# A change to a kernel

A Trainium2 kernel in raw Bass. Each change is traced through the code before it is run; then its result is given, and at the end why.

## The inputs

From the reference program:

~~~python
kernel_name = 'mk_gps_d2_gnn_r16_f355c3'
~~~

The reference program's inputs, by name, type and shape:

~~~text
x: float32 [625, 768]
src: int32 [10000]
dst: int32 [10000]
edge_type_3: int32 [10000]
node_type_3: int32 [625]
L0_gnn_node_emb: float32 [3, 128]
L0_gnn_w_rel1: float32 [3, 896, 896]
L0_gnn_w_root1: float32 [896, 896]
L0_gnn_b1: float32 [896]
L0_gnn_w_rel2: float32 [3, 896, 768]
L0_gnn_w_root2: float32 [896, 768]
L0_gnn_b2: float32 [768]
L0_gnn_w_rel3: float32 [3, 768, 768]
L0_gnn_w_root3: float32 [768, 768]
L0_gnn_b3: float32 [768]
L0_mix_W_qkv: float32 [768, 2304]
L0_mix_b_qkv: float32 [2304]
L0_mix_W_proj: float32 [768, 768]
L0_mix_b_proj: float32 [768]
L0_mix_random_features: float32 [256, 64]
L0_ffn_w_fc: float32 [192, 768]
L0_ffn_b_fc: float32 [192]
L0_ffn_w_proj: float32 [768, 192]
L0_ffn_b_proj: float32 [768]
L0_ffn_alpha_e: float32 [3]
L0_ffn_alpha_r: float32 [3]
L1_gnn_W: float32 [768, 768]
L1_gnn_b: float32 [768]
L1_mix_W_qkv: float32 [768, 2304]
L1_mix_W_proj: float32 [768, 768]
L1_mix_b_proj: float32 [768]
L1_mix_gamma: float32 [768]
L1_mix_beta: float32 [768]
L1_mix_random_features: float32 [256, 64]
L1_ffn_Wg_s: float32 [1, 768, 1536]
L1_ffn_Wu_s: float32 [1, 768, 1536]
L1_ffn_Wd_s: float32 [1, 1536, 768]
L1_ffn_Wg_r: float32 [8, 768, 1536]
L1_ffn_Wu_r: float32 [8, 768, 1536]
L1_ffn_Wd_r: float32 [8, 1536, 768]
L1_ffn_W_router: float32 [768, 8]
L1_ffn_expert_bias: float32 [8]
~~~

## The kernel

This version passes the check below. Parts that the changes do not touch are left out, as marked.

~~~python
from contextlib import ExitStack
import numpy as np
import concourse.bass as bass
from concourse import mybir
F32 = mybir.dt.float32
F32R = mybir.dt.float32r
BF16 = mybir.dt.bfloat16
F16 = mybir.dt.float16
I32 = mybir.dt.int32
U32 = mybir.dt.uint32
ALU = mybir.AluOpType
ACT = mybir.ActivationFunctionType
AX = mybir.AxisListType
P = 128
NODES = 625
TT = (NODES + P - 1) // P
TS = [min(P, NODES - P * t) for t in range(TT)]
ROWS = [(t, 0, P) for t in range(TT - 1)] + [(TT - 1, 0, 112), (TT - 1, 112, TS[TT - 1])]
HN = 314
NT = 2 * HN
# ... lines 21 to 25 left out
EDGES = 10000
EP = 125
ET = EDGES // EP
RELS = 3
# ... lines 30 to 36 left out
EXPERTS = 8
# ... lines 38 to 40 left out
RING_SLOTS = 2
def weight_view(w):
    return w.rearrange("(k p) n -> p k n", p=P)
class Ring:
    def __init__(self, k):
        self.raw = k.sb("ring_raw", [P, RING_SLOTS, WE_GNN], F32)
# ... lines 47 to 56 left out
        self.ring, self.chunks, self.base = ring, chunks, len(ring.parts)
# ... lines 58 to 66 left out
def load_chunk(sp, st, n):
# ... lines 68 to 71 left out
    dst = ring.raw[:, g % RING_SLOTS, 0:kt * cols].rearrange("p (k c) -> p k c", c=cols)
# ... lines 73 to 82 left out
def ring_high(act, st, n):
# ... lines 84 to 91 left out
    act.activation(ring.hi[:, g % RING_SLOTS, 0:size], ring.raw[:, g % RING_SLOTS, 0:size], ACT.Copy).then_inc(ring.hi_done, 1)
def ring_low(dve, st, n):
# ... lines 94 to 97 left out
    raw, hi, lo = [b[:, g % RING_SLOTS, 0:size] for b in (ring.raw, ring.hi, ring.lo)]
    dve.wait_ge(ring.hi_done, g + 1)
    dve.tensor_tensor(lo, raw, hi.bitcast(F32), ALU.subtract).then_inc(ring.lo_done, 1)
# ... lines 101 to 150 left out
        ts = TS[t]
# ... lines 152 to 169 left out
def phase_attend(k, name, second, rf=None):
    FUNC = ACT.Exp if second else ACT.Relu
    KV_SCALE = 1.0 / MF if second else 1.0 / (DH * MF)
    with ExitStack() as ctx:
# ... lines 174 to 211 left out
        qk_pair = {KEYS: k.pair[1], QUERIES: k.pair[2]}
# ... lines 213 to 218 left out
        def query_pair(m):
            return k.pair[0] if m % 2 == 0 else k.pair[3]
        def kv_bank(hd):
            if not second:
                return k.pair[1][:, hd, MF:2 * MF].rearrange("p (e v) -> p e v", v=P)
            return k.pair[1][:, hd, 0:2 * VW].rearrange("p (e v) -> p e v", v=VW)
# ... lines 225 to 230 left out
        def num_pair(hd):
            return k.pair[0] if hd == 0 else k.pair[3 if second else 1]
# ... lines 233 to 255 left out
        def _(pe):
# ... lines 257 to 321 left out
            def features_q(p):
                for m in range(4):
# ... lines 324 to 337 left out
                    pair = query_pair(m)
                    hd, e = divmod(m, 2)
                    for a in range(2):
                        for h in range(2):
                            mm = pe.matmul(pair[:, h, 0:HN], rf2[:, a, e * P:(e + 1) * P],
                                           qk[:, QUERIES, hd, h * HN:(h + 1) * HN],
                                           start=(a == 0), stop=(a == 1 and not second))
                    if second:
                        if m == 0:
                            pe.wait_ge(s["sq_lo"], qk_count(p, QUERIES))
                        for a in range(2):
                            for h in range(2):
                                mm = pe.matmul(pair[:, h, 0:HN], nh[:, m * P:(m + 1) * P],
# ... lines 351 to 369 left out
            def by_values(p):
                for hd in (1, 0):
                    for t in range(TT):
                        for a in range(2):
                            mm = pe.matmul(k.pair[1][:, hd, 0:MF], vt[0:TS[t], t, 2 * p + hd, :],
# ... lines 375 to 377 left out
            def turn_values(p, hd):
# ... lines 379 to 382 left out
                for e in range(2):
                    mm = pe.transpose(kv_bank(hd)[:, e, :], by_value[:, hd, e * P:(e + 1) * P], k.ident[:])
# ... lines 385 to 426 left out
            for a in range(2):
                mm = pe.transpose(k.banks[7][0:DH, a * P:(a + 1) * P], rfin[:, a, :], k.ident[:])
# ... lines 429 to 450 left out
        def _(act):
# ... lines 452 to 463 left out
            def qk_high(p, a, heads=(0, 1)):
# ... lines 465 to 470 left out
                for hd in heads:
# ... lines 472 to 474 left out
                    else:
                        ins = act.activation(dst, src, ACT.Identity, bias=bq[own(hd), a * PAIRS + p:a * PAIRS + p + 1])
# ... lines 477 to 508 left out
            for p in range(PAIRS):
                for t in range(TT):
# ... lines 511 to 514 left out
                    if second:
# ... lines 516 to 521 left out
                        for hd in range(2):
                            half = slice(hd * MF, (hd + 1) * MF)
                            ins = act.activation(pf[0:TS[t], t % 2, half], key_bank(t)[:, half], FUNC,
                                                 bias=key_norm[0:TS[t], 2 * t + hd:2 * t + hd + 1])
# ... lines 526 to 565 left out
                else:
                    act.wait_ge(s["by_mm"], 2 * p + 1)
                    act.activation(by_value[:, 1, :], k.pair[1][:, 1, 0:MF], ACT.Copy).then_inc(s["by_act"], 1)
# ... lines 569 to 582 left out
                if second:
                    if p >= 1:
                        act.wait_ge(s["at_out"], p)
                    for n, hd in enumerate((1, 0)):
                        act.wait_ge(s["at_mm"], 2 * p + n + 1)
                        act.activation(halves(den[own(hd), :]), num_pair(hd)[other(hd), :, 0:HN], ACT.Identity,
                                       bias=tiny[other(hd), 0:1]).then_inc(s["den_f"], 1)
# ... lines 590 to 597 left out
        def _(dve):
# ... lines 599 to 672 left out
            for p in range(PAIRS):
# ... lines 674 to 715 left out
                if second:
# ... lines 717 to 720 left out
                    for hd in range(2):
# ... lines 722 to 724 left out
                        ins = dve.tensor_scalar(kvf[:, ms, other(hd)], kv_bank(hd)[:, :, DH:DH + 1].broadcast_to([P, 2, DH]),
# ... lines 726 to 729 left out
                else:
                    dve.wait_ge(s["by_mm"], 2 * p + 2)
                    dve.tensor_copy(by_value[:, 0, :], k.pair[1][:, 0, 0:MF]).then_inc(s["by_dve"], 1)
# ... lines 733 to 749 left out
                    dve.wait_ge(s["at_out"], 2 * p + n + 1)
                    dve.tensor_tensor(at_part, num_pair(hd)[own(hd), :, 0:HN], at_part, ALU.add).then_inc(s["num_f"], 1)
                if second:
# ... lines 753 to 759 stand in the diff
EMBED_AT = 7
EMBED_TILE = 3
PROJ_BANKS = 4
INVERSE_AT = (0, 1, 2, 3, 6, 7)
def phase_project(k, name, src, dst, edge_type, node_emb, node_type):
    flat = k.psum[:].rearrange("p b n -> p (b n)")
    with ExitStack() as ctx:
        k.begin(ctx)
        st = k.streams[name]
        at = k.gnn[:, RELS * TT * NT:(RELS * TT + 2 * KD) * NT].rearrange("p (j a n) -> p j a n", j=KD, a=2)
        at_f = feature_major(k.a)
        raw = k.sb("count_raw", [P, 2, NT], F32)
        quot = k.sb("digit_quot", [P, 2, NT], F32)
        upper = k.sb("digit_upper", [P, 2, NT], F32)
# ... lines 774 to 780 stand in the diff
        emb_f = k.sb("node_emb_turned", [P, RELS], F32)
        own = k.sb("own_type", [P, 1], F32)
        spare = k.a[:].rearrange("p t d -> p (t d)")
        cuts = np.cumsum([0, RELS * ET, 2 * (STEPS + 1), ET, STEPS + 1, STEPS, SW, NT, NT]).tolist()
        part = [slice(a, b) for a, b in zip(cuts, cuts[1:])]
        edges_i = spare[0:EP, part[0]].bitcast(I32).rearrange("p (i n) -> p i n", n=ET)
        ends = spare[0:EP, part[1]].rearrange("p (a n) -> p a n", a=2)
        kind = spare[0:EP, part[2]]
        weight = spare[0:EP, part[3]]
        keep = spare[:, part[4]]
        iota_i = spare[:, part[5]].bitcast(I32)
        type_i = spare[:, part[6]].bitcast(I32)[:, 0:NODES]
# ... lines 793 to 799 stand in the diff
        st.freed.update({c: (s["proj_mm"], TT * (c + 1)) for c in range(3)})
        block = ctx.enter_context(k.nc.Block())
        pieces = count_pieces()
        def proj_bank(i):
            return k.banks[PROJ_BANK[i]]
        def steps_needed(eng):
            return eng.value_load(k.steps[0:1, 0:1], min_val=1, max_val=STEPS)
        @block.sync
        def _(sp):
            def raw_tile(t):
                if t >= 2:
                    sp.wait_ge(s["decoded"], t - 1)
                else:
                    sp.wait_ge(k.raw_saved, 16)
                sp.dma_start(raw[:, t % 2, :], k.raw_dram[:, t * NT:(t + 1) * NT]).then_inc(raw_loaded[t % 2], 16)
# ... lines 815 to 820 left out
            for i, e in enumerate((src, dst, edge_type)):
                sp.dma_start(edges_i[:, i, :], e.rearrange("(p j) -> p j", p=EP)).then_inc(s["edges_loaded"], 16)
# ... lines 823 to 825 left out
            load_chunk(sp, st.next, 1)
        @block.gpsimd
        def _(pool):
# ... lines 829 to 852 stand in the diff
                    for t, c0, c1, opens in pieces:
# ... lines 854 to 860 stand in the diff
                for j in range(KD):
                    pe.wait_ge(s["t_lo"], j + 1)
                    for t in range(PROJ_BANKS):
# ... lines 864 to 869 left out
            for c in range(3):
                pe.wait_ge(*st.split(c))
                wh = st.views(c)
                for t in range(TT):
# ... lines 874 to 879 stand in the diff
                        before = max(n for n in range(i) if PROJ_BANK[n] == PROJ_BANK[i])
                        pe.wait_ge(s["proj_out"], before + 1)
                    for j in range(KD):
                        mm = split_product(pe, proj_bank(i)[0:TS[t], 0:256],
                                           [at[:, j, a, t * P:t * P + TS[t]] for a in range(2)],
                                           [w[:, j, :] for w in wh], j == 0, j == KD - 1)
                    mm.then_inc(s["proj_mm"], 1)
# ... lines 887 to 893 stand in the diff
                    mm = pe.matmul(k.pair[2][:, h, 0:HN], k.ones[:], k.C[:, 0, t, h * HN:(h + 1) * HN],
                                   start=(t == 0), stop=(t == TT - 1))
        @block.scalar
        def _(act):
# ... lines 898 to 901 left out
            act.activation(k.ones[:], quot[:, 0, 0:P], ACT.Copy).then_inc(s["ones_r"], 1)
            act.wait_ge(s["shift_made"], 1)
            act.wait_ge(s["ones_r"], 1)
            for t in range(TT):
                act.wait_ge(raw_loaded[t % 2], 16 * (t // 2 + 1))
                if t >= 2:
                    act.wait_ge(s["upper"], t - 1)
                act.activation(quot[:, t % 2, :], raw[:, t % 2, :], ACT.Identity, bias=shift[:, 0:1],
                               scale=1.0 / BASE).then_inc(s["quot"], 1)
                act.wait_ge(s["upper"], t + 1)
                if t >= 2:
                    act.wait_ge(s["top_digit"], t - 1)
                act.activation(quot2[:, t % 2, :], upper[:, t % 2, :], ACT.Identity, bias=shift[:, 0:1],
                               scale=1.0 / BASE).then_inc(s["quot2"], 1)
# ... lines 916 to 923 left out
        def _(dve):
            link = Link(dve, s["chain"])
            def upper_digits(t):
                dve.wait_ge(s["quot"], t + 1)
                if t >= 2:
                    dve.wait_ge(s["quot2"], t - 1)
# ... lines 930 to 956 stand in the diff
                    rows = slice(32 * g, 32 * (g + 1))
                    ins = dve.tensor_scalar(own[rows, :], own[rows, :], -32.0 * g, None, ALU.add)
                link(ins)
                dve.wait_ge(s["types_loaded"], 16)
                link(dve.tensor_copy(type_f, type_i))
                dve.tensor_scalar(k.kind_rows[:, 0:NODES], type_f, own[:, 0:1], None, ALU.is_equal)
# ... lines 963 to 965 left out
            def edges_again():
                dve.wait_ge(s["iota_made"], 1)
                dve.tensor_copy(iota[:], iota_i)
# ... lines 969 to 976 left out
                for r in range(RELS):
                    dve.tensor_scalar(weight[:, r * ET:(r + 1) * ET], kind, float(r), None, ALU.is_equal)
                dve.memset(ends[:, :, STEPS:STEPS + 1], 0.0)
# ... lines 980 to 991 stand in the diff
                dve.wait_ge(s["steps_made"], 1)
            def hot_rows(g):
                dve.tensor_scalar(src_hot[:], iota[0:EP, :], ends[:, 0, g], None, ALU.is_equal)
# ... lines 995 to 1001 stand in the diff
                with dve.Fori(0, steps) as g:
                    slot = dve.value_load(k.slots[0:1, bass.ds(g, 1)], min_val=0, max_val=RELS - 1)
                    dve.wait_ge(s["tile_mm"], g + 1)
                    dve.wait_ge(s["added"], g * TT + TT + 1)
                    for t in range(TT):
                        c = k.C[:, bass.ds(slot, 1), t, :].rearrange("p a n -> p (a n)")
                        dve.scalar_tensor_tensor(c, c.bitcast(F32), keep[:, bass.ds(g, 1)], flat[:, t * NT:(t + 1) * NT],
                                                 ALU.mult, ALU.add).then_inc(s["added"], 1)
                    hot_rows(bass.ds(g + 1, 1))
            dve.memset(quot[:, 0, 0:P], 1.0).then_inc(s["ones_f"], 1)
# ... lines 1012 to 1015 left out
            dve.memset(shift[:], -(BASE / 2 - 1) / BASE).then_inc(s["shift_made"], 1)
# ... lines 1017 to 1023 left out
            for i in range(3 * TT):
                c, t = i // TT, i % TT
                x = k.x[0:TS[t], t, c * 256:(c + 1) * 256]
                dve.wait_ge(s["proj_mm"], i + 1)
                dve.tensor_tensor(x, proj_bank(i)[0:TS[t], 0:256], x, ALU.add).then_inc(s["proj_out"], 1)
# ... lines 1029 to 1035 stand in the diff
                    ring_low(dve, st, 1 + i // TT)
                if i == EMBED_AT:
# ... lines 1038 to 1044 stand in the diff
BASE = 256
TO_INT = 1.5 * 2 ** 23
def count_pieces():
    pieces, seen = [], set()
# ... lines 1049 to 1082 left out
def phase_start(k, src, dst, edge_type, b_qkv, b_proj, rf):
    flat = k.psum[:].rearrange("p b n -> p (b n)")
    with ExitStack() as ctx:
        k.begin(ctx)
        xn = k.sb("n0_xn", [P, TT, D], F32)
        edges_i = k.sb("n0_edges_i", [ET, 3, EP], I32)
        edges_r = k.sb("n0_edges_r", [ET, 3, EP], F32)
        zeros = k.sb("n0_zeros", [1, 512], BF16)
        edges_f = k.sb("n0_edges_f", [EP, 3, ET], F32)
        weight = k.sb("n0_edge_weight", [EP, 1 + RELS, ET], F32)
        iota_i = k.sb("n0_iota_i", [P, SW], I32)
        iota = k.sb("n0_iota", [P, SW], F16)
        begin_i = k.sb("n0_begin_i", [EP, ET], I32)
        begin = k.sb("n0_begin", [EP, ET], F32)
        within = k.sb("n0_within", [EP, ET], F16)
        away = k.sb("n0_away", [EP, 2, SW], F16)
        minus = k.sb("n0_minus", [EP, 2, ET], F32)
        src_hot = k.sb("n0_src_hot", [EP, UNROLL, SW], BF16)
        dst_hot = k.sb("n0_dst_hot", [EP, ET, WINDOW], BF16)
        raw = k.sb("n0_raw", [P, TT * NT], F32)
        s = signals(k, "n0", (
            "x_loaded", "small_in", "edges", "consts", "ones_made", "iota_made", "chain", "var_ready", "root_ready", "xn_ready", "turned",
            "hi_done", "lo_done", "zeros_made", "edges_cast", "edges_turned", "begun", "weighed", "away", "hot", "act_hot", "strip", "tile_mm", "raw_act",
            "raw_dve"))
        block = ctx.enter_context(k.nc.Block())
        edges_t = k.banks[7][0:EP, 0:3 * ET].rearrange("p (i n) -> p i n", n=ET)
# ... lines 1109 to 1111 left out
        def _(sp):
            for i, e in enumerate((src, dst, edge_type)):
                sp.dma_start(edges_i[:, i, :], e.rearrange("(j p) -> j p", p=EP)).then_inc(s["edges"], 16)
# ... lines 1115 to 1125 left out
            sp.dma_start(k.raw_dram, raw[:]).then_inc(k.raw_saved, 16)
        @block.gpsimd
        def _(pool):
            pool.iota(iota_i[:], [[1, SW]], base=0, channel_multiplier=0).then_inc(s["iota_made"], 1)
            for g in range(ET // GROUP):
                first, slope = window_line(g)
                pool.iota(begin_i[:, g * GROUP:(g + 1) * GROUP], [[slope, GROUP]], base=first, channel_multiplier=0)\
# ... lines 1133 to 1135 left out
            pool.memset(k.ident[:], 0.0).then_inc(s["consts"], 1)
            pool.wait_ge(s["consts"], 1)
            pool.affine_select(out=k.ident[:], in_=k.ident[:], compare_op=ALU.not_equal, fill=1.0, base=0,
                               pattern=[[-1, P]], channel_multiplier=1).then_inc(s["consts"], 1)
        @block.vector
        def _(dve):
            link = Link(dve, s["chain"])
# ... lines 1143 to 1150 stand in the diff
                places = within[:, at].rearrange("p (j o) -> p j o", o=1).broadcast_to([EP, GROUP, WINDOW])
                dve.tensor_tensor(dst_hot[:, at, :], columns, places, ALU.is_equal).then_inc(s["strip"], 1)
            def low(i):
                t, j0, j1 = X_TURNS[i]
                dve.wait_ge(s["hi_done"], i + 1)
                at = slice(t * P, t * P + TS[t])
# ... lines 1157 to 1162 stand in the diff
            dve.wait_ge(s["iota_made"], 1)
            dve.tensor_copy(iota[:], iota_i[:])
            dve.wait_ge(s["edges"], 48)
# ... lines 1166 to 1169 left out
            link(dve.tensor_copy(edges_f[:], edges_t))
            dve.tensor_tensor(within[:], edges_f[:, 1, :], begin[:], ALU.subtract)
            dve.tensor_scalar(minus[:, 0, :], edges_f[:, 0, :], -1.0, None, ALU.mult)
            for r in range(RELS):
                ins = dve.tensor_scalar(weight[:, 1 + r, :], edges_f[:, 2, :], float(r), None, ALU.is_equal)
            link(ins)
            link(dve.scalar_tensor_tensor(weight[:, 0, :], weight[:, 2, :], float(BASE), weight[:, 1, :], ALU.mult, ALU.add))
            link(dve.scalar_tensor_tensor(weight[:, 0, :], weight[:, 3, :], float(BASE ** 2), weight[:, 0, :],
                                          ALU.mult, ALU.add))
            dve.tensor_scalar(minus[:, 1, :], weight[:, 0, :], -1.0, None, ALU.mult).then_inc(s["weighed"], 1)
            for n in range(FIRST_HOTS):
                if n % GROUP == 0:
                    strips(n // GROUP)
                if n not in ON_ACT:
                    hot(n)
# ... lines 1185 to 1192 left out
            for n in range(FIRST_HOTS, ET):
                if n % GROUP == 0:
                    strips(n // GROUP)
                if n not in ON_ACT:
                    hot(n)
                i, rest = divmod(n - TURN_AT - LOW_AFTER, TURN_EVERY)
                if 0 <= i < len(X_TURNS) and rest == 0:
                    low(i)
            dve.wait_ge(s["tile_mm"], ET)
            dve.tensor_copy(raw[:, RAW_CUT:TT * NT], flat[:, RAW_CUT:TT * NT]).then_inc(s["raw_dve"], 1)
        @block.scalar
        def _(act):
            def hot(n):
# ... lines 1206 to 1214 stand in the diff
                act.wait_ge(s["turned"], i + 1)
                act.activation(k.xt[:, j0:j1, 0, t * P:t * P + TS[t]], x_turned(j0, j1, TS[t]), ACT.Copy)\
                    .then_inc(s["hi_done"], 1)
            act.wait_ge(s["weighed"], 1)
            for n in ON_ACT:
                if n < FIRST_HOTS:
                    hot(n)
# ... lines 1222 to 1224 left out
            for n in range(FIRST_HOTS - ACT_LEAD, ET):
                if n + ACT_LEAD in ON_ACT and n + ACT_LEAD >= FIRST_HOTS:
                    hot(n + ACT_LEAD)
# ... lines 1228 to 1232 left out
            for c in range(0, RAW_CUT, 1024):
                act.activation(raw[:, c:c + 1024], flat[:, c:c + 1024], ACT.Copy).then_inc(s["raw_act"], 1)
        @block.tensor
        def _(pe):
            def turn(i):
# ... lines 1238 to 1241 left out
                else:
                    pe.wait_ge(s["hot"], 1)
                for j in range(j0, j1):
                    mm = pe.transpose(k.banks[7][:, (j - j0) * P:(j - j0) * P + TS[t]], xn[0:TS[t], t, j * P:(j + 1) * P],
                                      k.ident[0:TS[t], 0:TS[t]])
# ... lines 1247 to 1252 left out
            for i in range(3):
                mm = pe.transpose(edges_t[:, i, :], edges_r[:, i, :], k.ident[0:ET, 0:ET])
            mm.then_inc(s["edges_turned"], 1)
            for n in range(ET):
# ... lines 1257 to 1260 left out
                else:
                    pe.wait_ge(s["hot"], n + 1 - len([m for m in ON_ACT if m < n]))
                u = n % UNROLL
                for t, c0, c1, h0 in window_pieces(n):
                    mm = pe.matmul(flat[:, c0:c1], src_hot[:, u, t * P:(t + 1) * P], dst_hot[:, n, h0:h0 + c1 - c0],
# ... lines 1266 to 1299 left out
def phase_rgcn(k, name, h_in, h_out, d_in, d_out, bias, layer, led=0):
# ... lines 1301 to 1304 left out
    with ExitStack() as ctx:
# ... lines 1306 to 1330 left out
        begins, seen = {}, set()
# ... lines 1332 to 1343 left out
        def _(sp):
            sp.dma_start(b[:], bias.rearrange("(m p) -> p m", p=P), allow_slow_non_contiguous=True).then_inc(s["small"], 16)
            stream_loads(sp, st)
        @block.gpsimd
        def _(pool):
            k.clear_last(pool)
            if layer == 0:
                edges = k.total_dram.rearrange("p (t n) -> p t n", n=NT)
                for r in range(RELS):
                    counts = k.C[:, r, :, :].bitcast(F32)
# ... lines 1354 to 1361 left out
        def _(pe):
            def sum_counts(r):
                if r == 2:
                    pe.wait_ge(s["sum_read"], 2)
                for t in range(TT):
                    for h in range(2):
                        mm = pe.matmul(k.pair[2 + r % 2][:, h, 0:HN], k.ones[:], k.C[:, r, t, h * HN:(h + 1) * HN],
# ... lines 1369 to 1381 left out
            for job in jobs:
# ... lines 1383 to 1406 left out
                for m in range(cuts[c][1] // P):
                    i = g_at[c, r] + m
                    pair = k.pair[2 + i % 2]
# ... lines 1410 to 1413 left out
                    if kind == "G":
                        v, col = y_of[c, r]
                        pe.wait_ge(s["y_lo"], TT * (v + 1))
                        for t in range(TT):
                            for a in range(2):
                                for h in range(2):
                                    mm = pe.matmul(pair[:, h, 0:HN], y[0:TS[t], v % 2, t, a, col + m * P:col + (m + 1) * P],
                                                   k.C[0:TS[t], r, t, h * HN:(h + 1) * HN],
                                                   start=(t == 0 and a == 0), stop=(t == TT - 1 and a == 1))
                    else:
# ... lines 1424 to 1426 left out
                        for j in range(full):
                            mm = split_product_wide(pe, pair, [v[:, j, :] for v in wh],
                                                    lambda b_, h: h_in(j)[:, b_, h * HN:(h + 1) * HN], j == 0, j == kt - 1)
                        if layer == 0:
                            pe.wait_ge(s["ew_lo"], n + 1)
                            for h in range(2):
                                mm = pe.matmul(pair[:, h, 0:HN], ew[0:TYPE_ROWS, n % 2, cols],
# ... lines 1434 to 1478 left out
        def _(dve):
            link = Link(dve, s["chain"])
            def inverse(r, h):
                if r >= 1:
                    dve.wait_ge(s["sum_mm"], r)
                sums = k.pair[2 + r % 2][:, h, 0:HN]
                dve.tensor_scalar(pos[:], sums, 0.0, None, ALU.is_gt)
# ... lines 1486 to 1500 left out
            for job in jobs:
# ... lines 1502 to 1519 left out
                for m in range(ms):
                    i = g_at[c, r] + m
                    src = k.pair[2 + i % 2][:, :, 0:HN]
# ... lines 1523 to 1550 left out
def turn_into(pe, k, src, t, banks):
    for j in range(KD):
        mm = pe.transpose(banks[j // 4][:, (j % 4) * P:(j % 4) * P + TS[t]], src[0:TS[t], j * P:(j + 1) * P],
                          k.ident[0:TS[t], 0:TS[t]])
# ... lines 1555 to 1563 left out
        at = slice(t * P, t * P + TS[t])
# ... lines 1565 to 1579 left out
GELU_C = float(np.sqrt(2.0 / np.pi))
# ... lines 1581 to 1587 left out
def phase_last_layer_ffn(k, name, h_in, bias, w_fc, b_fc, w_proj, b_proj, alpha_e, alpha_r, led):
# ... lines 1589 to 1592 left out
    with ExitStack() as ctx:
# ... lines 1594 to 1625 left out
        s = signals(k, name, (
            "small", "chain", "inv_turned", "inv_read", "y_mm", "y_hi", "y_lo", "g_mm", "g_read", "deg_ready", "deg_root",
            "ffn_in", "scaled", "w_turned", "w_hi", "w_lo", "row_hi", "edge_set",
            "mv_ready", "root_ready", "shift_made", "xn_ready", "turned", "t_hi", "t_lo",
# ... lines 1630 to 1669 left out
        def _(sp):
            sp.dma_start(b[:], bias.partition_broadcast(P)).then_inc(s["small"], 16)
# ... lines 1672 to 1687 left out
        def _(pe):
            def turn_weights(n):
# ... lines 1690 to 1694 left out
                if n < 3:
                    for jj in range(2):
                        for g in range(2):
                            c0, j = jj * H_FF + g * HP, 2 * n + jj
                            mm = pe.transpose(k.banks[7][:, c0:c0 + HP], fc[:, g, j * P:(j + 1) * P], k.ident[0:HP, 0:HP])
                else:
                    g, side = divmod(n - 3, 2)
                    for i in range(3):
                        mm = pe.transpose(k.banks[7][0:HP, i * P:(i + 1) * P], pr[:, 3 * side + i, g * HP:(g + 1) * HP], k.ident[:])
                mm.then_inc(s["w_turned"], 1)
            def message_tile(c, r, t):
# ... lines 1706 to 1708 left out
                for u in range(TT):
                    for a in range(2):
                        mm = pe.matmul(g_bank(i)[0:TS[t], 0:W], k.C[0:TS[u], r, u, t * P:t * P + TS[t]],
# ... lines 1712 to 1771 left out
            def turn_inverses():
                for t in range(TT):
                    for r in range(RELS):
                        at = RELS * t + r
                        mm = pe.transpose(k.banks[7][0:TS[t], at:at + 1], k.inv[0:1, r, t * P:t * P + TS[t]], k.ident[0:1, 0:1])
# ... lines 1777 to 1832 left out
        def _(act):
# ... lines 1834 to 1840 left out
            def root(n):
                t0, t1 = PARTS[n]
                act.wait_ge(s["mv_ready"], t1)
                act.activation(k.root[:, t0:t1], k.mv[:, t0:t1, 1], ACT.Sqrt, bias=eps[:, 0:1]).then_inc(s["root_ready"], 1)
            def normal(n):
                t0, t1 = PARTS[n]
                act.wait_ge(s["shift_made"], n + 1)
                for t in range(t0, t1):
# ... lines 1849 to 1851 left out
                    act.activation(xn(t)[0:ts, :], k.x[0:ts, t, :], ACT.Identity, bias=k.shift[0:ts, t:t + 1],
# ... lines 1853 to 1856 left out
            def hidden_in(u):
# ... lines 1858 to 1860 left out
                act.activation(sq[u], src, ACT.Square, bias=bf[:, g:g + 1]).then_inc(s["h_f"], 1)
                act.activation(hf[u], src, ACT.Identity, bias=bf[:, g:g + 1]).then_inc(s["h_f"], 1)
# ... lines 1863 to 1870 left out
            def root2(n):
                t0, t1 = PARTS[n]
                act.wait_ge(s["mv2_ready"], t1)
                act.activation(k.root[:, t0:t1], k.mv[:, t0:t1, 1], ACT.Sqrt, bias=eps[:, 0:1]).then_inc(s["root2_ready"], 1)
            def normal2(n):
                t0, t1 = PARTS[n]
                act.wait_ge(s["shift2_made"], n + 1)
                for t in range(t0, t1):
                    ts = TS[t]
                    act.activation(k.a[0:ts, t, :], k.x[0:ts, t, :], ACT.Identity, bias=k.shift[0:ts, t:t + 1],
# ... lines 1881 to 1937 left out
        def _(dve):
            link = Link(dve, s["chain"])
            def coefficients():
                dve.memset(eps[:], EPS)
                dve.wait_ge(s["ffn_in"], 16 * 6)
                link(dve.tensor_reduce(sum_r[:], al[:, 3:6], AX.X, ALU.add))
# ... lines 1944 to 1947 left out
                dve.tensor_copy(by_row[:, 0:3], coef[:, 0:1].broadcast_to([P, 3]))
# ... lines 1949 to 1956 left out
            def degrees():
# ... lines 1958 to 1960 left out
                link(dve.tensor_scalar(count[:], count[:], TO_INT, -TO_INT, ALU.add, ALU.add))
                link(dve.tensor_tensor(count[:], count[:], absent[:], ALU.subtract))
                link(dve.tensor_reduce(deg[:], count[:], AX.X, ALU.add))
# ... lines 1964 to 2005 left out
            def low(t):
                dve.wait_ge(s["t_hi"], t + 1)
                turned_low(dve, k, t, turn_banks(t)).then_inc(s["t_lo"], 1)
            def scale(n):
                dve.wait_ge(s["mv_ready"], PARTS[n][1])
                inverse_root(dve, link, k, *PARTS[n], s["root_ready"], n + 1).then_inc(s["shift_made"], 1)
# ... lines 2012 to 2053 left out
            for n, (kind, c, r) in enumerate(body):
# ... lines 2055 to 2074 left out
                if n == 1:
                    degrees()
# ... lines 2077 to 2094 left out
            low(0)
            last_message(4)
            low(1)
            low(2)
            scale(1)
            cubic(0)
            low(3)
            low(4)
# ... lines 2103 to 2122 left out
def gnn_block(k, I):
    with ExitStack() as ctx:
        k.enter(ctx)
        k.gnn = k.sb("gnn_sb", [P, (RELS * TT + 2 * K1) * NT], F32R)
        k.C = k.gnn[:, 0:RELS * TT * NT].rearrange("p (r t n) -> p r t n", t=TT, n=NT)
        k.ones = k.sb("ones_r", [P, P], F32R)
        k.steps = k.sb("count_steps", [P, 1], I32)
# ... lines 2130 to 2146 left out
def phase_mix_out(k, name, b_proj, gamma, beta, x_src, bias, router, shared):
    UNITS = 3 * TT
    BANKS = 6
    with ExitStack() as ctx:
        k.begin(ctx)
        st = k.streams[name]
        at = k.sb(f"{name}_at", [P, KD, 2, NT], F32R)
# ... lines 2154 to 2165 left out
        s = signals(k, name, (
            "rows_loaded", "x_loaded", "total_loaded", "chain", "shift_made", "t_hi", "t_lo", "xn_made", "u_mm", "proj_out",
# ... lines 2168 to 2180 left out
        def _(sp):
            load_chunk(sp, st, 2)
            for i, row in enumerate((b_proj, gamma, beta, bias)):
# ... lines 2184 to 2255 left out
        def _(act):
            def root(n):
                t0, t1 = PARTS[n]
                act.wait_ge(s["mv_ready"], t1)
                act.activation(k.root[:, t0:t1], k.mv[:, t0:t1, 1], ACT.Sqrt, bias=eps[:, 0:1]).then_inc(s["root_ready"], 1)
            def root3(n):
                t0, t1 = PARTS[n]
                act.wait_ge(s["mv3_ready"], t1)
                act.activation(k.root[:, t0:t1], k.mv[:, t0:t1, 1], ACT.Sqrt, bias=eps[:, 0:1]).then_inc(s["root3_ready"], 1)
            def normal(n):
                t0, t1 = PARTS[n]
                act.wait_ge(s["shift3_made"], n + 1)
                for t in range(t0, t1):
                    ts = TS[t]
                    act.activation(y_sb[0:ts, t, :], k.x[0:ts, t, :], ACT.Identity, bias=k.shift[0:ts, t:t + 1],
# ... lines 2271 to 2274 left out
            def again(t):
                if t == 0:
                    act.wait_ge(s["shift_made"], 1)
                    act.wait_ge(s["x_loaded"], 16 * len(ROWS))
                act.activation(y_sb[0:TS[t], t, :], k.x[0:TS[t], t, :], ACT.Identity, bias=shift[0:TS[t], t:t + 1],
# ... lines 2280 to 2305 left out
            for t in range(3, TT):
                act.activation(y_sb[0:TS[t], t, :], y_sb[0:TS[t], t, :], ACT.Identity, bias=k.shift[0:TS[t], t:t + 1],
# ... lines 2308 to 2317 left out
        def _(dve):
# ... lines 2319 to 2341 left out
            def loops():
                dve.wait_ge(s["total_loaded"], 16)
                for t in range(TT):
                    ts = TS[t]
                    ins = dve.tensor_tensor(total[0:ts, t, t * P:t * P + ts], total[0:ts, t, t * P:t * P + ts],
                                            k.ident[0:ts, 0:ts], ALU.add)
# ... lines 2348 to 2384 left out
            def low(t):
                dve.wait_ge(s["xt_hi"], t + 1)
                turned_low(dve, k, t, turn_banks(t)).then_inc(s["xt_lo"], 1)
            dve.scalar_tensor_tensor(shift[:], k.mv[:, :, 0], -1.0, k.rstd[:], ALU.mult, ALU.mult)\
                .then_inc(s["shift_made"], 1)
# ... lines 2390 to 2425 left out
            for t in range(TT):
                low(t)
# ... lines 2428 to 2452 left out
def phase_router_shared(k, name, wg, wu, wd, routed):
# ... lines 2454 to 2456 left out
    with ExitStack() as ctx:
# ... lines 2458 to 2464 left out
        iota = k.sb(f"{name}_iota", [P, P], F32)
# ... lines 2466 to 2471 left out
        hot = k.sb(f"{name}_hot", [P, TT, 2, EXPERTS], F32)
# ... lines 2473 to 2478 left out
        ones = k.sb(f"{name}_ones", [P, P], BF16)
# ... lines 2480 to 2485 left out
        before = k.sb(f"{name}_before", [P, 2, EXPERTS + 1], F32)
# ... lines 2487 to 2493 left out
        at = k.sb(f"{name}_at", [P, TT, 2], F32)
# ... lines 2495 to 2517 left out
        router_bank, rank_bank, logit_pair = k.banks[6], k.banks[7], k.pair[3][0:EXPERTS, :, :]
        def gate_pair(f):
            return k.pair[2 * f % 3]
        def up_pair(f):
            return k.pair[(2 * f + 1) % 3]
# ... lines 2523 to 2550 left out
        def _(pool):
            k.clear_last(pool)
            pool.iota(iota_i[:], [[1, P]], base=0, channel_multiplier=0)
            pool.iota(token_i[:], [[P, TT]], base=0, channel_multiplier=1)
            pool.iota(spare_i[:], [[1, 1]], base=SPARE, channel_multiplier=1).then_inc(s["iota_made"], 1)
            pool.memset(later[:], 1.0).then_inc(s["later_made"], 1)
            pool.wait_ge(s["later_made"], 1)
            pool.affine_select(out=later[:], in_=later[:], compare_op=ALU.is_gt, fill=0.0, base=0,
# ... lines 2559 to 2565 left out
        def _(pe):
# ... lines 2567 to 2573 left out
            def turn_logits():
                pe.wait_ge(s["logits_out"], 1)
                for t in range(TT):
                    mm = pe.transpose(router_bank[0:TS[t], t * EXPERTS:(t + 1) * EXPERTS], turned[:, t * P:t * P + TS[t]],
                                      k.ident[0:EXPERTS, 0:EXPERTS])
# ... lines 2579 to 2670 left out
        def _(act):
# ... lines 2672 to 2674 left out
            act.activation(halves(turned[:]), logit_pair[:, :, 0:HN], ACT.Identity, bias=k.router_b[:, 0:1]).then_inc(s["logits_out"], 1)
# ... lines 2676 to 2704 left out
        def _(dve):
            link = Link(dve, s["chain"])
            def choose():
# ... lines 2708 to 2725 left out
                dve.tensor_tensor(selb[:], hot[:, :, 0, :], hot[:, :, 1, :], ALU.add).then_inc(s["sel_made"], 1)
# ... lines 2727 to 2831 left out
            def low(f):
# ... lines 2833 to 2878 left out
CH_ELEMS = KD // 2 * CH_COLS
# ... lines 2880 to 2886 left out
RAWS = 6
# ... lines 2888 to 2904 left out
    at = i % RAWS
# ... lines 2906 to 2910 left out
def phase_routed_experts(k, name, routed, shared):
    with ExitStack() as ctx:
        k.begin(ctx)
        raw = [k.moe_raw[:, r * CH_ELEMS:(r + 1) * CH_ELEMS] for r in range(RAWS)]
# ... lines 2915 to 3043 left out
        def _(act):
            def weight_high(j, i):
# ... lines 3046 to 3048 left out
                act.activation(whi[:, slot, :], raw[i % RAWS], ACT.Copy).then_inc(s["hi_done"], 1)
# ... lines 3050 to 3134 left out
        def _(dve):
            def low(j, i):
# ... lines 3137 to 3399 left out
def phase_shared_last(k, name, wg, wu, wd, out):
    SPL = 3
    CH = 6
    with ExitStack() as ctx:
# ... lines 3404 to 3406 left out
        after, between = RING * CH_ELEMS + SPL * WE_MOE, SPL * WE_MOE
# ... lines 3408 to 3417 left out
        def raw(i):
# ... lines 3419 to 3429 left out
        def _(sp):
            def load(i):
                wait_low(sp, i - RAW)
                sp.dma_start(raw(i).rearrange("p (k c) -> p k c", c=GC), src[i]).then_inc(loaded[i], 16)
# ... lines 3434 to 3499 left out
        def _(act):
            def split_high(i):
# ... lines 3502 to 3504 left out
                act.activation(whi[:, i % SPL, :], raw(i), ACT.Copy).then_inc(s["hi_done"], 1)
# ... lines 3506 to 3586 left out
    def sb(self, name, shape, dt):
        return self.inner.enter_context(self.nc.sbuf_tensor(name, shape, dt))
# ... lines 3589 to 3604 left out
        k.banks = [psum[:, b, :] for b in range(8)]
        k.pair = [psum[:, 2 * b:2 * b + 2, :] for b in range(4)]
# ... lines 3607 to 3609 left out
        k.ident = k.sb("ident", [P, P], F32)
        k.one = k.sb("one", [P, 1], F32)
# ... lines 3612 to 3637 left out
        for st, after in zip(in_order, in_order[1:]):
# ... lines 3639 to 3674 left out
~~~

## The check

Each version is built for the chip and then run in the instruction-level simulator with its race detector on. The run must end, and the outputs must be finite and agree with the reference within bounds. A version can fail by a data race, a semaphore race, a deadlock, NaN or inf, wrong values, a read of memory that it has not written, or a refusal by the build. The simulator fills memory that was never written with NaN and refuses most reads of bytes that still belong to an earlier tile.

## Change 1, to the kernel above

~~~diff
--- before.py
+++ after.py
@@ -753,7 +753,7 @@
                     for n, hd in enumerate((1, 0)):
                         dve.wait_ge(s["at_mm"], 2 * p + n + 1)
                         dve.tensor_copy(halves(at_f[own(hd), p, :]), num_pair(hd)[own(hd), :, 0:HN]).then_inc(s["num_f"], 1)
-CHECK_AT = 11
+CHECK_AT = 9
 LOOP_AT = 12
 EARLY = 3
 PROJ_BANK = (2, 3, 4, 5, 6, 7, 2, 3, 4, 5, 6, 2, 7, 0, 1)
@@ -774,7 +774,8 @@
         quot2 = k.sb("digit_quot2", [P, 2, NT], F32)
         shift = k.sb("digit_shift", [P, 1], F32)
         over = k.sb("count_over", [P, 2], F32R)
-        checks = k.sb("count_checks", [P, TT + 5], F32)
+        checks = k.sb("count_checks", [P, 3], F32)
+        last_row = k.sb("count_last_row", [P, P], F32R)
         iota = k.sb("iota", [P, SW], F16)
         src_hot = k.sb("src_hot", [EP, SW], BF16)
         dst_hot = k.sb("dst_hot", [EP, NT], BF16)
@@ -793,7 +794,7 @@
         type_f = spare[:, part[7]][:, 0:NODES]
         s = signals(k, name, (
             "chain", "t_hi", "t_lo", "proj_mm", "proj_out", "raw_loaded0", "raw_loaded1", "ones_f", "ones_r",
-            "shift_made", "quot", "upper", "quot2", "low", "top_digit", "decoded", "over_made", "check_mm", "steps_made",
+            "shift_made", "quot", "upper", "quot2", "low", "top_digit", "decoded", "tail_zero", "over_made", "check_mm", "steps_made",
             "edges_loaded", "emb_loaded", "types_loaded", "iota_made", "own_made", "emb_zero", "emb_hi",
             "hot", "tile_mm", "added"))
         raw_loaded = (s["raw_loaded0"], s["raw_loaded1"])
@@ -829,24 +830,18 @@
             k.clear_last(pool)
             pool.iota(own[:], [[0, 1]], base=0, channel_multiplier=1,
                       allow_small_or_imprecise_dtypes=True).then_inc(s["own_made"], 1)
+            pool.wait_ge(s["own_made"], 1)
+            pool.memset(k.C[96:P, :, TT - 1, :].bitcast(F32), 0.0).then_inc(s["tail_zero"], 1)
+            pool.wait_ge(s["tail_zero"], 1)
             pool.wait_ge(s["t_lo"], KD)
             pool.iota(iota_i, [[1, SW]], base=0, channel_multiplier=0).then_inc(s["iota_made"], 1)
         @block.tensor
         def _(pe):
             def check():
-                pe.wait_ge(s["ones_r"], 1)
-                pe.wait_ge(s["decoded"], TT)
-                for r in range(RELS):
-                    for u in range(TT):
-                        for h in range(2):
-                            pe.matmul(k.pair[0][:, h, 0:HN], k.ones[:], k.C[:, r, u, h * HN:(h + 1) * HN],
-                                      start=(r == 0 and u == 0), stop=(r == RELS - 1 and u == TT - 1))
                 pe.wait_ge(s["over_made"], 1)
-                pe.matmul(k.banks[1][:, HN:HN + 2], k.ones[:], over[:], start=True, stop=True).then_inc(s["check_mm"], 1)
-            def count_again():
+                pe.matmul(k.banks[1][:, 0:2], last_row[:], over[:], start=True, stop=True).then_inc(s["check_mm"], 1)
+            def count_again(steps):
                 pe.wait_ge(s["proj_out"], LOOP_AT)
-                pe.wait_ge(s["steps_made"], 1)
-                steps = steps_needed(pe)
                 with pe.Fori(0, steps) as g:
                     pe.wait_ge(s["added"], g * TT + TT + 1)
                     pe.wait_ge(s["hot"], g + 1)
@@ -854,7 +849,6 @@
                         mm = pe.matmul(flat[:, c0:c1], src_hot[:, t * P:(t + 1) * P], dst_hot[:, c0 - t * NT:c1 - t * NT],
                                        start=opens, stop=True, skip_group_check=True)
                     mm.then_inc(s["tile_mm"], 1)
-                return steps
             def first_tiles():
                 pe.wait_ge(*st.split(0))
                 wh = st.views(0)
@@ -874,6 +868,9 @@
                     i = c * TT + t
                     if i < PROJ_BANKS:
                         continue
+                    if i == LOOP_AT:
+                        pe.wait_ge(s["steps_made"], 1)
+                        steps = steps_needed(pe)
                     if i > LOOP_AT:
                         pe.wait_ge(s["added"], steps * TT + (i - LOOP_AT + 1))
                     elif PROJ_BANK[i] in PROJ_BANK[:i]:
@@ -887,7 +884,8 @@
                     if i == CHECK_AT:
                         check()
                     if i == LOOP_AT:
-                        steps = count_again()
+                        count_again(steps)
+            pe.wait_ge(s["ones_r"], 1)
             pe.wait_ge(s["proj_out"], LOOP_AT + 1)
             for t in range(TT):
                 for h in range(2):
@@ -930,27 +928,32 @@
                 dve.tensor_scalar(upper[:, t % 2, :], quot[:, t % 2, :], TO_INT, -TO_INT, ALU.add, ALU.add)\
                     .then_inc(s["upper"], 1)
             def digits(t):
-                up = upper[:, t % 2, :]
+                ts = TS[t]
+                up = upper[0:ts, t % 2, :]
                 dve.wait_ge(s["upper"], t + 1)
-                dve.scalar_tensor_tensor(k.C[:, 0, t, :], up, -float(BASE), raw[:, t % 2, :], ALU.mult, ALU.add)\
+                if t == TT - 1:
+                    dve.wait_ge(s["tail_zero"], 1)
+                dve.scalar_tensor_tensor(k.C[0:ts, 0, t, :], up, -float(BASE), raw[0:ts, t % 2, :], ALU.mult, ALU.add)\
                     .then_inc(s["low"], 1)
                 dve.wait_ge(s["quot2"], t + 1)
-                dve.tensor_scalar(k.C[:, 2, t, :], quot2[:, t % 2, :], TO_INT, -TO_INT, ALU.add, ALU.add)\
+                dve.tensor_scalar(k.C[0:ts, 2, t, :], quot2[0:ts, t % 2, :], TO_INT, -TO_INT, ALU.add, ALU.add)\
                     .then_inc(s["top_digit"], 1)
                 dve.wait_ge(s["top_digit"], t + 1)
-                dve.tensor_reduce(checks[:, t:t + 1], k.C[:, 2, t, :].bitcast(F32), AX.X, ALU.max)
-                dve.scalar_tensor_tensor(k.C[:, 1, t, :], k.C[:, 2, t, :].bitcast(F32), -float(BASE), up,
+                dve.scalar_tensor_tensor(k.C[0:ts, 1, t, :], k.C[0:ts, 2, t, :].bitcast(F32), -float(BASE), up,
                                          ALU.mult, ALU.add).then_inc(s["decoded"], 1)
             def decode(step):
                 if step % 2 == 0:
                     upper_digits(step // 2)
                 else:
                     digits(step // 2)
-            def largest():
-                dve.wait_ge(s["decoded"], TT)
-                link(dve.tensor_reduce(checks[:, TT:TT + 1], checks[:, 0:TT], AX.X, ALU.max))
-                dve.tensor_scalar(over[:], checks[:, TT:TT + 1].broadcast_to([P, 2]), float(BASE), None, ALU.is_ge)\
-                    .then_inc(s["over_made"], 1)
+            def degrees_out_of_range():
+                degrees = raw[:, (TT - 1) % 2, :]
+                dve.tensor_copy(last_row[:], k.ident[:, P - 1:P].broadcast_to([P, P]))
+                dve.tensor_reduce(checks[:, 0:1], degrees, AX.X, ALU.max)
+                link(dve.tensor_reduce(checks[:, 1:2], degrees, AX.X, ALU.add))
+                link(dve.tensor_scalar(checks[:, 1:2], checks[:, 1:2], float(EDGES), None, ALU.not_equal))
+                dve.scalar_tensor_tensor(over[:], checks[:, 0:1].broadcast_to([P, 2]), float(BASE),
+                                         checks[:, 1:2].broadcast_to([P, 2]), ALU.is_ge, ALU.add).then_inc(s["over_made"], 1)
             def type_rows():
                 dve.wait_ge(s["own_made"], 1)
                 for g in range(1, 4):
@@ -980,12 +983,8 @@
                 link(dve.memset(weight[:, STEPS:STEPS + 1], 0.0))
             def steps_to_take():
                 dve.wait_ge(s["check_mm"], 1)
-                a, b, c, d = [checks[:, TT + 1 + i:TT + 2 + i] for i in range(4)]
-                dve.tensor_copy(a, k.banks[1][:, HN:HN + 1])
-                link(dve.tensor_reduce(b, k.pair[0][:, :, 0:HN], AX.XY, ALU.add))
-                link(dve.tensor_scalar(b, b, float(EDGES), None, ALU.not_equal))
-                link(dve.tensor_tensor(c, a, b, ALU.add))
-                link(dve.tensor_scalar(d, c, 0.5, None, ALU.is_gt))
+                d = checks[:, 2:3]
+                link(dve.tensor_scalar(d, k.banks[1][:, 0:1], 0.5, None, ALU.is_gt))
                 dve.tensor_scalar(k.steps[:], d, float(STEPS - 1), 1.0, ALU.mult, ALU.add)
                 dve.tensor_scalar(weight, weight, d[0:EP, :], None, ALU.mult)
                 dve.tensor_scalar(keep[:, 0:1], d, -1.0, 1.0, ALU.mult, ALU.add).then_inc(s["steps_made"], 1)
@@ -995,7 +994,6 @@
                 dve.tensor_scalar(dst_hot[:], iota[0:EP, 0:NT], ends[:, 1, g], weight[:, g], ALU.is_equal,
                                   ALU.mult).then_inc(s["hot"], 1)
             def count_again():
-                steps_to_take()
                 dve.memset(checks[:, 1:2], 0.0).then_inc(s["added"], TT + 1)
                 hot_rows(slice(0, 1))
                 steps = steps_needed(dve)
@@ -1029,7 +1027,7 @@
                 if i + EARLY < 2 * TT:
                     decode(i + EARLY)
                 if i + EARLY == 2 * TT - 1:
-                    largest()
+                    degrees_out_of_range()
                 if i == EMBED_AT + 2:
                     edges_again()
                 if i in (TT, 2 * TT):
@@ -1038,7 +1036,9 @@
                     type_rows()
                 if i == EMBED_AT + 1:
                     embedding_low()
-                if i == CHECK_AT:
+                if i == CHECK_AT + 1:
+                    steps_to_take()
+                if i == LOOP_AT - 1:
                     count_again()
 UNROLL = 16
 SW = TT * P
@@ -1143,8 +1143,8 @@
             def hot(n):
                 if n >= UNROLL:
                     dve.wait_ge(s["tile_mm"], n - UNROLL + 1)
-                dve.tensor_scalar(src_hot[:, n % UNROLL, :], iota[0:EP, :], edges_f[:, 0, n:n + 1], weight[:, 0, n:n + 1],
-                                  ALU.is_equal, ALU.mult).then_inc(s["hot"], 1)
+                dve.tensor_scalar(src_hot[:, n % UNROLL, 0:NT], iota[0:EP, 0:NT], edges_f[:, 0, n:n + 1],
+                                  weight[:, 0, n:n + 1], ALU.is_equal, ALU.mult).then_inc(s["hot"], 1)
             def strips(g):
                 at = slice(g * GROUP, (g + 1) * GROUP)
                 columns = iota[0:EP, 0:WINDOW].rearrange("p (o w) -> p o w", o=1).broadcast_to([EP, GROUP, WINDOW])
@@ -1157,6 +1157,7 @@
                 dve.tensor_tensor(k.xt[:, j0:j1, 1, at], x_turned(j0, j1, TS[t]), k.xt[:, j0:j1, 0, at].bitcast(F32),
                                   ALU.subtract).then_inc(s["lo_done"], 1)
             dve.memset(zeros[:], 0.0).then_inc(s["zeros_made"], 1)
+            dve.memset(src_hot[:, :, NT:SW], 1.0)
             dve.memset(k.xt[:, :, :, NODES:NT].bitcast(F32), 0.0)
             dve.memset(k.mv[:], 1.0)
             dve.memset(k.bn[:], 0.0)
@@ -1206,9 +1207,10 @@
                 i = ON_ACT.index(n)
                 if n >= UNROLL:
                     act.wait_ge(s["tile_mm"], n - UNROLL + 1)
-                act.activation(away[:, i % 2, :], iota[0:EP, :], ACT.Abs, bias=minus[:, 0, n:n + 1]).then_inc(s["away"], 1)
+                act.activation(away[:, i % 2, 0:NT], iota[0:EP, 0:NT], ACT.Abs, bias=minus[:, 0, n:n + 1])\
+                    .then_inc(s["away"], 1)
                 act.wait_ge(s["away"], i + 1)
-                act.activation(src_hot[:, n % UNROLL, :], away[:, i % 2, :], ACT.Relu, bias=weight[:, 0, n:n + 1],
+                act.activation(src_hot[:, n % UNROLL, 0:NT], away[:, i % 2, 0:NT], ACT.Relu, bias=weight[:, 0, n:n + 1],
                                scale=minus[:, 1, n:n + 1]).then_inc(s["act_hot"], 1)
             def high(i):
                 t, j0, j1 = X_TURNS[i]
~~~

### Trace

1. The diff, in order.
- `CHECK_AT` goes from 11 to 9. `checks` shrinks to [P, 3]. `last_row` [P, P] F32R is new, and so is semaphore `tail_zero`.
- Pool memsets `k.C[96:P, :, 4, :]`.
- PE `check` becomes one matmul into bank 1, columns 0:2. `count_again` takes `steps`. The wait on `steps_made` and the load move to i = 12. The wait on `ones_r` moves to the final sums.
- DVE `digits` writes only `0:ts` rows. `degrees_out_of_range` replaces `largest`. `steps_to_take` is shortened and runs at i = 10; `count_again` stays at i = 11.
- Phase start: `src_hot` columns 628:640 are set to 1.0. `hot` on DVE and ACT writes and reads only 0:628.

2. What does the 1.0 region produce? TT = 5, so SW = 640, NT = 628, UNROLL = 16. The lhsT for t = 4 is columns 512:640, so rows 116..127 of raw tile 4 come from columns 628..639. For each edge slot the row receives the unweighted `dst_hot`. Row 127 is therefore the in-degree of each destination, with no factor of 256 or 65536. Columns 625..627 of `src_hot` are inside 0:NT and match no node, so rows 113..115 stay zero.

3. Who writes every `src_hot` byte before PE reads? DVE's `dve.memset(src_hot[:, :, NT:SW], 1.0)` precedes all `hot` calls. For DVE slots PE waits on `hot`, a later increment of the same queue, which the Trainium skill calls strict FIFO. For ACT slots, ACT has passed `act.wait_ge(s["weighed"], 1)`, raised by DVE after the memset, before `act_hot`. Slot reuse at n = 16 rewrites only 0:628 after `tile_mm` >= 1, so the ones persist to n = 79. `away` is written and read over 0:NT alike. All bytes are covered.

4. Is the check equivalent in value? Every count for a (relation, source, destination) is at most the destination's degree. Degree below 256 bounds every digit, and a packed value stays below 2^24. An edge that misses its window drops from `dst_hot`, so the degree sum falls below `EDGES` = 10000 and `not_equal` yields 1. Both sums are exact in fp32. The new test is stricter than a per-count test, but a flagged case runs the full recount, which is still right.

5. Does the degree row leak into the counts? Raw tile 4 rows 116..127 now hold degrees. `digits(4)` has `ts = TS[4]` = 113 and writes C rows 0..112 in all three relations. Rows 113..127 come from Pool's `memset(k.C[96:P, :, TT - 1, :].bitcast(F32), 0.0)`, starting at partition 96 and covering rows 96..127. The overlap 96..112 is ordered: DVE runs `dve.wait_ge(s["tail_zero"], 1)` before its first write in tile 4. The full-partition sums with `k.ones` thus see zeros. `at` begins at `RELS * TT * NT`, outside the memset. GpSimd writes SBUF only, which is allowed.

6. Can the Pool waits stall? `own_made` and `tail_zero` are each raised by the instruction just before. `iota_made` comes after them and after `t_lo`; its use in `edges_again` is at i = 9, while `digits(4)` is at i = 6. Nothing in the memset waits on DVE. There is no cycle.

7. The raw slot for degrees: `raw[:, (TT - 1) % 2, :]` is slot 0, holding tile 4. At i = 6, i + EARLY = 9 runs `decode(9)` = `digits(4)`, then `degrees_out_of_range`. DVE has passed `quot` >= 5, and ACT waited for `raw_loaded[0]` at 48 before raising it. No tile 5 is loaded, so no overwrite follows.

8. DVE hazards in the new function. The max goes to `checks[:, 0:1]`; the add goes to column 1 under `link`. The in-place `not_equal` is linked as well. The final `scalar_tensor_tensor` reads both: (max >= 256) + flag. The first reduce has no wait of its own. Does it land in time? Two linked instructions follow it on an in-order queue, and the skill says even one intervening DVE operation removes the stale read. `last_row` also precedes `over_made` on that queue.

9. The matmul: `last_row[k, m]` = ident[k, 127], which is 1 only for k = 127. The output is `over[127, n]` on all partitions. Other rows of `over` are finite sums of 0/1 flags times zero. `checks` has no uninitialised column in use: 0 and 1 are written at i = 6, column 2 at i = 10.

10. PSUM bank 1. `PROJ_BANK` first uses bank 0 at i = 13 and bank 1 at i = 14. PE writes bank 1 at i = 9 after `over_made`. DVE reads it at i = 10 after `check_mm`. PE's next writes are banks 6 and 2, then 7. The embedding's PE lines are left out, and no printed line puts it in bank 1. The recount rewrites bank 1 only after `steps_made` and `added` >= 6, both after the read.

11. Wait cycle around the moved code. DVE i = 6 needs `proj_mm` 7; PE `check` at i = 9 needs DVE i = 6. DVE i = 10 needs `proj_mm` 11 and `check_mm`, both issued before PE i = 12. PE i = 12 waits for `steps_made`, given at DVE i = 10. PE `count_again` waits `proj_out` >= 12, from DVE i = 11, then `added` >= 6 and `hot` >= 1 from DVE `count_again` at i = 11. DVE then waits `tile_mm` >= 1, which PE gives. The chain advances.

12. Loop trips. With no flag d = 0, so steps = 1, weight = 0 and keep[0] = 1: C = C + 0. `added` ends at 11. PE i = 13 waits 5 + 2 = 7, which means t = 0 has been read and bank 0 is free. i = 14 waits 8, so t = 0 and t = 1 are done and bank 1 is free. With the flag, middle trip g waits `added` >= 5g + 6, unchanged. The tile at i = 12 sits in bank 7, while flat ends at column 3140 in bank 6.

13. Does `steps_to_take` at i = 10 precede something it modifies? `weight` is built by `edges_again` at i = 9, and `keep[:, 0:1]` is written once more at i = 10. It uses `d` only after `link`. `k.steps` is written before the instruction that raises `steps_made`, so both value loads are ordered. `count_again` overwrites `checks[:, 1:2]`, no longer needed.

14. Removed waits. `ones_r` is now waited before the final `k.ones` sums, the only printed use of `k.ones` on PE in this phase. On PE, `decoded` >= TT was needed only by the removed sums; the final ones wait on `proj_out` >= 13, after DVE's decoding and recount. Growth is 512 bytes for `last_row` less 28 for `checks`, small; the total cannot be formed.

15. Weighing: no printed line gives a fault. The riskiest new access is the full-partition read of C tile 4, whose rows 113..127 only Pool writes; `dve.wait_ge(s["tail_zero"], 1)` in `digits(4)` closes it. What remains is the unseen embedding bank use and the SBUF total. The forecast is a pass.

Verdict before the run: it passes the check (chance of passing: 88 in 100).

### Result

The version passed the check.

## Why change 1 passed

A near version failed with a data race:

~~~text
RaceCondition: Serialization hazard (Pool instruction with Q7 core 6 writing SBUF partitions 96-111 then Pool instruction with Q7 core 0 writing SBUF partitions 96-111): the earlier instruction is Pool instruction #20 and engine Pool is only synchronized with Pool instructions through #19 when the current instruction issues; two Q7 cores both reading, or both writing, the same 16 SBUF partitions at the same time can corrupt data and hang the Pool engine (seen on trn2 hardware). Make the Pool engine wait for the earlier instruction's completion before it issues the current one.
Earlier instruction:
[cut]
~~~

From that version to this one:

~~~diff
--- before.py
+++ after.py
@@ -831,5 +831,7 @@
             pool.iota(own[:], [[0, 1]], base=0, channel_multiplier=1,
                       allow_small_or_imprecise_dtypes=True).then_inc(s["own_made"], 1)
+            pool.wait_ge(s["own_made"], 1)
             pool.memset(k.C[96:P, :, TT - 1, :].bitcast(F32), 0.0).then_inc(s["tail_zero"], 1)
+            pool.wait_ge(s["tail_zero"], 1)
             pool.wait_ge(s["t_lo"], KD)
             pool.iota(iota_i, [[1, SW]], base=0, channel_multiplier=0).then_inc(s["iota_made"], 1)
~~~

The easiest place to break was the added Pool memset of `k.C[96:P, :, TT - 1, :]`. The message states the deciding rule: two Q7 cores must not both write the same 16 partitions at once, and the Pool engine is to wait for the earlier instruction's completion before it issues the current one. Cores count from the operand's start partition. In `pool.iota(own[:], ...)`, which starts at 0, core 6 writes partitions 96-111. In the memset, which starts at 96, core 0 writes them. The bytes differ, but the partitions are the same.

The near version had no wait between the two and was refused with exactly this order: core 6 first, then core 0. The passing version adds `pool.wait_ge(s["own_made"], 1)`, so the iota has completed before the memset issues.

The second added line, `pool.wait_ge(s["tail_zero"], 1)`, guards the mirror pair: the memset, then `pool.iota(iota_i, ...)`, which starts at 0 again. The `t_lo` wait there does not wait for the memset's completion. No printed run fails on that pair alone, so its need is likely (not run).

The kernel before had no memset at 96 between the two iotas; both printed operands start at 0, so the same core served the same partitions. The values hold because `digits(4)` waits for `tail_zero` before it writes rows 0..112, leaving rows 113..127 zero.

On a chip. No chip run of this version is shown, and a pass in the simulator leaves that open.

The trace in hindsight. The forecast was right, but the core hazard was missed. Step 5 settled the values of the tail rows. Step 6 looked at the two Pool waits only as a possible stall and never asked what they order; step 15 then named the `tail_zero` wait in `digits(4)` as the line that closes the riskiest access, which leaves the order of cores 6 and 0 on partitions 96-111 untouched. One clause of step 15 is false: Pool is not the only writer of rows 113..127 of C tile 4, since the recount's `scalar_tensor_tensor` writes `k.C[:, bass.ds(slot, 1), t, :]` over all 128 partitions; its lhsT columns from 625 on match no node, so it adds zero there and the values stand. The recounted numbers hold: 113 rows, 48 for slot 0, `added` 6 to 11 with waits of 7 and 8, flat end 3140 in bank 6. Step 10 rested on left-out embedding lines, step 13 on left-out writers of `keep`, and step 14 could form no space total; the pass settles these for the build and simulator only.

To carry over. When a Pool instruction with a different start partition is added between others, map each Q7 core from its operand's start and require a completion wait wherever different cores touch the same 16 partitions, even if the bytes are disjoint.
